# A change to a kernel

A Trainium2 kernel in Tile for eight cores. Each change is traced through the code before it is run; then its result is given, and at the end why.

## The inputs

From the reference program:

~~~python
kernel_name = 'mk_xattn_ffn_d1_seqx_r4_bb3742'
~~~

The reference program's inputs, by name, type and shape, before any split over the cores:

~~~text
x: bfloat16 [4, 512, 512]
ctx_512: bfloat16 [4, 512, 128]
L0_xattn_W0: bfloat16 [8, 128, 64]
L0_xattn_a_self0: bfloat16 [8, 64]
L0_xattn_a_neigh0: bfloat16 [8, 64]
L0_xattn_b0: bfloat16 [8, 64]
L0_xattn_W1: bfloat16 [8, 512, 64]
L0_xattn_a_self1: bfloat16 [8, 64]
L0_xattn_a_neigh1: bfloat16 [8, 64]
L0_xattn_b1: bfloat16 [8, 64]
L0_ffn_gate_w: bfloat16 [16, 512]
L0_ffn_expert_up_w: bfloat16 [16, 704, 512]
L0_ffn_expert_down_w: bfloat16 [16, 512, 352]
L0_ffn_shared_up_w: bfloat16 [1408, 512]
L0_ffn_shared_down_w: bfloat16 [512, 704]
~~~

## The kernel

This version passes the check below. Parts that the changes do not touch are left out, as marked.

~~~python
import concourse.bass as bass
import concourse.tile as tile
from concourse import mybir
from concourse.masks import make_identity
from contextlib import ExitStack
from concourse.libnrt import PhysicalAddress, get_dma_mask_from_physical, logical_to_physical_core_id
F32 = mybir.dt.float32
BF = mybir.dt.bfloat16
I32 = mybir.dt.int32
U32 = mybir.dt.uint32
ACT = mybir.ActivationFunctionType
ALU = mybir.AluOpType
AX = mybir.AxisListType
GROUPS = [4, 4, 4, 2, 1, 1]
# ... lines 15 to 19 left out
def kernel(tc, ins, outs):
    nc = tc.nc
    x = ins["x"]
    ctx = ins["ctx_512"]
    out = outs[0]
    V = nc.vector
    S = nc.scalar
    T = nc.tensor
    with ExitStack() as es:
        cpool = es.enter_context(tc.sbuf_pool(name="const", bufs=1))
        wpool = es.enter_context(tc.sbuf_pool(name="wts", bufs=1))
        ppool = es.enter_context(tc.sbuf_pool(name="persist", bufs=1))
        psA = es.enter_context(tc.psum_pool(name="psA", bufs=1))
# ... lines 33 to 43 stand in the diff
        xt = gpool.tile([128, 4, 512], BF, name="xt")
        for t in range(4):
            nc.scalar.dma_start(out=xt[:, t, :], in_=x[0, t * 128:(t + 1) * 128, :])
        ctxn = gpool.tile([128, 4, 128], BF, name="ctxn")
        nc.sync.dma_start(out=ctxn[:], in_=ctx[0].rearrange("(c p) f -> p c f", p=128))
        w0 = gpool.tile([128, 8, 64], BF, name="w0")
        nc.sync.dma_start(out=w0[:], in_=ins["L0_xattn_W0"].rearrange("h f o -> f h o"))
        bb = gpool.tile([1, 2, 512], BF, name="bb")
        nc.sync.dma_start(out=bb[:, 0], in_=ins["L0_xattn_b0"].rearrange("h o -> (h o)").unsqueeze(0))
        nc.sync.dma_start(out=bb[:, 1], in_=ins["L0_xattn_b1"].rearrange("h o -> (h o)").unsqueeze(0))
        gwn = gpool.tile([16, 512], BF, name="gwn")
# ... lines 55 to 64 stand in the diff
        nc.sync.dma_start(out=xo[:], in_=x[0, bass.ds(offs, 256), :].rearrange("(t p) d -> p t d", p=128))
        offpe = (nc.tensor.partition_id() % 2) * 256
        su = wpool.tile([128, 4, 1408], BF, name="su")
        sd = wpool.tile([128, 6, 512], BF, name="sd")
        nc.sync.dma_start_transpose(out=su[:], in_=ins["L0_ffn_shared_up_w"][:, :])
        for i in range(2):
            nc.sync.dma_start_transpose(out=sd[:, 3 * i:3 * i + 2, :], in_=ins["L0_ffn_shared_down_w"][:, 352 * i:352 * i + 256])
            nc.sync.dma_start_transpose(out=sd[:, 3 * i + 2:3 * i + 3, :], in_=ins["L0_ffn_shared_down_w"][:, 352 * i + 224:352 * i + 352])
        eus, eds, where = [], [], []
        uw, dw = ins["L0_ffn_expert_up_w"], ins["L0_ffn_expert_down_w"]
        def load_group(pool, gi):
            e0 = sum(GROUPS[:gi])
            k = GROUPS[gi]
            eu = pool.tile([128, 4, k * 704], BF, name=f"eu{gi}")
            ed = pool.tile([128, 3, k * 512], BF, name=f"ed{gi}")
            nc.sync.dma_start_transpose(out=eu[:], in_=uw[e0:e0 + k].rearrange("e h d -> (e h) d"))
            dv = dw[e0:e0 + k].rearrange("e d h -> (e d) h")
            nc.sync.dma_start_transpose(out=ed[:, 0:2, :], in_=dv[:, 0:256])
            nc.sync.dma_start_transpose(out=ed[:, 2:3, :], in_=dv[:, 224:352])
            eus.append(eu)
            eds.append(ed)
            where.extend((gi, j) for j in range(k))
        for gi in range(2):
            load_group(wpool, gi)
        zz = cpool.tile([128, 512], BF, name="zz")
        nc.gpsimd.memset(zz[:], 0.0)
        ident = cpool.tile([128, 128], BF, name="ident")
# ... lines 92 to 99 stand in the diff
        nc.gpsimd.affine_select(out=triu[:], in_=ones[:], pattern=[[1, 128]], compare_op=ALU.is_gt,
                                fill=0.0, base=0, channel_multiplier=-1)
        iota1 = cpool.tile([128, 256], BF, name="iota1")
        nc.gpsimd.iota(iota1[:], [[1, 256]], base=1, channel_multiplier=0, allow_small_or_imprecise_dtypes=True)
        iota16 = cpool.tile([128, 16], F32, name="iota16")
        nc.gpsimd.iota(iota16[:], [[1, 16]], base=0, channel_multiplier=0, allow_small_or_imprecise_dtypes=True)
        m32 = cpool.tile([128, 1], F32, name="m32")
        nc.gpsimd.memset(m32[:], 1.0)
        nc.gpsimd.memset(m32[0:32], 0.0)
        low = cpool.tile([128, 4, 4], F32, name="low")
        nc.gpsimd.memset(low[:], 1.0)
        nc.gpsimd.affine_select(out=low[:], in_=low[:], pattern=[[1, 4], [-1, 4]], compare_op=ALU.is_gt,
                                fill=0.0, base=0, channel_multiplier=0)
        y = ppool.tile([128, 2, 512], F32, name="y")
        xn = ppool.tile([128, 2, 512], BF, name="xn")
        xnT = ppool.tile([128, 4, 256], BF, name="xnT")
        posm = ppool.tile([128, 2, 16], F32, name="posm")
        cw = ppool.tile([128, 2, 16], F32, name="cw")
        ci = ppool.tile([1, 2, 16], I32, name="ci")
        sgu = [ppool.tile([128, 3, 2, 256], BF, name=f"sgu{k}") for k in range(2)]
        xgs = [ppool.tile([128, 4, 256], BF, name=f"xg{k}") for k in range(2)]
# ... lines 121 to 399 stand in the diff
            ms = tpool.tile([128, 2, 16], F32, name="ms")
            V.tensor_tensor(out=ms[:].rearrange("p t (g k) -> p (t g) k", g=4), in0=rank[:].unsqueeze(2).to_broadcast([128, 8, 4]),
                            in1=v[:].rearrange("p t (g k) -> p (t g) k", g=4), op=ALU.add)
            em = tpool.tile([128, 2, 8], F32, name="em")
            ei = tpool.tile([128, 2, 8], U32, name="ei")
            for t in range(2):
                V.max(out=em[:, t], in_=ms[:, t])
            for t in range(2):
                V.max_index(out=ei[:, t], in_max=em[:, t], in_values=ms[:, t])
            eif = tpool.tile([128, 2, 4], F32, name="eif")
            V.tensor_copy(eif[:], ei[:, :, 0:4])
# ... lines 411 to 445 stand in the diff
                V.memset(eps[:], 1e-5)
                Mb = sp.tile([128, 512], F32, name="Mb")
                ee = sp.tile([128, 512], F32, name="ee")
                e2 = sp.tile([128, 512], F32, name="e2")
                al = sp.tile([128, 512], BF, name="al")
                alT = sp.tile([128, 4, 128], BF, name="alT")
                aB = sp.tile([128, 2, 512], BF, name="aB")
                at = sp.tile([128, 2, 4, 8], F32, name="at")
                atT = sp.tile([8, 512], F32, name="atT")
                srow = sp.tile([8, 8, 128], F32, name="srow")
                V.memset(srow[:], 1.0)
                nc.gpsimd.affine_select(out=srow[:], in_=srow[:], pattern=[[-1, 8], [0, 128]], compare_op=ALU.is_equal,
                                        fill=0.0, base=0, channel_multiplier=1)
                st = sp.tile([128, 6], F32, name="st_s")
                ms4 = sp.tile([128, 4, 2], F32, name="ms4")
                small = sp.tile([128, 4], F32, name="small")
                r1 = sp.tile([128, 64], F32, name="r1")
# ... lines 463 to 469 stand in the diff
                S.activation(out=ms4[:, :, 1], in_=ms4[:, :, 1], func=ACT.Sqrt, bias=eps[:])
                V.reciprocal(ms4[:, :, 1], ms4[:, :, 1])
                feat, xT = oh, ohT
                pa, pb, pc = U[0][:].rearrange("p a b -> p (a b)"), U[1][:].rearrange("p a b -> p (a b)"), U[2][:].rearrange("p a b -> p (a b)")
                for l in range(2):
                    for k, nm in enumerate(("self", "neigh")):
                        nc.gpsimd.dma_start(out=aB[:, k], in_=ins[f"L0_xattn_a_{nm}{l}"].rearrange("h o -> (h o)").unsqueeze(0).to_broadcast([128, 512]))
                    with tc.For_i(0, 4) as mc:
                        for c in range(1 if l == 0 else 4):
                            src = ctxn[:, bass.ds(mc, 1), :].rearrange("p a b -> p (a b)") if l == 0 else h[:, bass.ds(mc, 1), c, :].rearrange("p a b -> p (a b)")
# ... lines 480 to 493 left out
                    with tc.For_i(0, 4) as t:
# ... lines 495 to 498 left out
                        with tc.For_i(0, 8) as hd:
# ... lines 500 to 510 left out
                            for c in range(4):
                                T.matmul(pb[:, c * 128:(c + 1) * 128], lhsT=al[:, c * 128:(c + 1) * 128], rhs=ident[:], start=True, stop=True)
                            V.tensor_copy(alT[:].rearrange("p a b -> p (a b)"), pb)
                            po = pc[:, 0:64]
                            T.matmul(po, lhsT=ones[0:1, :], rhs=bb[:, l, bass.ds(hd * 64, 64)], start=True, stop=False)
                            for c in range(4):
                                T.matmul(po, lhsT=alT[:, c, :], rhs=feat[:, c, bass.ds(hd * 64, 64)], start=False, stop=(c == 3))
                            S.activation(out=r1[:], in_=po, func=ACT.Relu, scale=-1.0)
                            S.activation(out=r1[:], in_=r1[:], func=ACT.Exp, scale=-1.0)
                            if l == 0:
                                V.scalar_tensor_tensor(out=h[:, bass.ds(t, 1), :, bass.ds(hd * 16, 16)].rearrange("q a c p -> q (a p) c"),
# ... lines 522 to 556 stand in the diff
            S.activation(out=fa(sg), in_=fa(U[c][:, 0, :]), func=ACT.Silu)
            if c == 2:
                S.activation(out=fa(uc), in_=fa(U[c][:, 1, :]), func=ACT.Copy, scale=m32[:])
# ... lines 560 to 574 stand in the diff
                    T.matmul(acc[t][:], lhsT=a[:, c, t * 128:(t + 1) * 128], rhs=sd[:, 3 * i + c, :],
                             start=(i == 0 and c == 0), stop=False, skip_group_check=True)
        def reg(eng, which, e, idx):
            hi = 512 if which else 256
            _, (r,) = nc.values_load_multi_w_load_instructions(
                ci[0:1, which, e:e + 1], engines=[eng.engine], min_val=1, max_val=hi,
                skip_runtime_bounds_check_because="counts of 256 tokens, clamped to at least 1 where they are made")
# ... lines 582 to 612 left out
        def eup(e, pr):
            n_pe = pr[0]
            n_act = reg(S, 0, e, 2 * e)
            gi, j = where[e]
# ... lines 617 to 627 left out
        def edown(e, a):
            gi, j = where[e]
# ... lines 630 to 636 left out
            S.copy(yy[:, 0], b1[:])
            for c in range(3):
                T.matmul(b2[:].shape_from_register(m_pe), lhsT=a[:, c, 128:256],
                         rhs=w[:, c, j * 512:(j + 1) * 512].shape_from_register(m_pe), start=(c == 0), stop=(c == 2))
            S.activation(out=yy[:, 1].shape_from_register(m_act), in_=b2[:].shape_from_register(m_act), func=ACT.Copy)
            return m_pe
        def scat(e, m_pe, PT):
            yy = yys[e % 2]
            for t in range(2):
# ... lines 646 to 657 stand in the diff
            a = eup(e, pr)
            pr = nxt
            nPT = gather(e + 1, pr) if e < 15 else None
            if late is not None:
                scat(*late)
            if e < 14:
# ... lines 664 to 689 left out
~~~

## The check

Each version is built for the chip and then run in the instruction-level simulator with its race detector on. The run must end, and the outputs must be finite and agree with the reference within bounds. A version can fail by a data race, a semaphore race, a deadlock, NaN or inf, wrong values, a read of memory that it has not written, or a refusal by the build. The simulator fills memory that was never written with NaN and refuses most reads of bytes that still belong to an earlier tile. Tile gives a tile its slot at its first write; tiles of one tag take their slots in the order in which the code first writes them, while other ready work may be reordered; a deadlock over slots is found when the kernel is built.

## Change 1, to the kernel above

~~~diff
--- before.py
+++ after.py
@@ -33,11 +33,7 @@
         acc = [psA.tile([128, 512], F32, name=f"acc{t}") for t in range(2)]
         U = [psA.tile([128, 2, 256], F32, name=f"U{c}") for c in range(3)]
         M = [psA.tile([128, 512], F32, name=f"M{k}") for k in range(3)]
-        gbanks = [u[:].rearrange("p a b -> p (a b)") for u in U] + [m[:] for m in M]
-        gcount = [0]
-        def gbank():
-            gcount[0] += 1
-            return gbanks[(gcount[0] - 1) % 6]
+        fp = es.enter_context(tc.sbuf_pool(name="ffn", bufs=2))
         ges = ExitStack()
         gpool = ges.enter_context(tc.sbuf_pool(name="gat", bufs=1))
         tpool = ges.enter_context(tc.sbuf_pool(name="tmp", bufs=2))
@@ -55,10 +51,10 @@
         nc.sync.dma_start(out=gwn[:], in_=ins["L0_ffn_gate_w"][:, :])
         w1 = gpool.tile([128, 8, 4, 64], BF, name="w1")
         nc.sync.dma_start(out=w1[:], in_=ins["L0_xattn_W1"].rearrange("h (p c) o -> p h c o", c=4))
-        av = gpool.tile([8, 2, 2, 64], BF, name="av")
+        av = gpool.tile([32, 64], BF, name="av")
         for l in range(2):
             for k, nm in enumerate(("self", "neigh")):
-                nc.scalar.dma_start(out=av[:, l, k, :], in_=ins[f"L0_xattn_a_{nm}{l}"][:, :])
+                nc.sync.dma_start(out=av[16 * l + 8 * k:16 * l + 8 * k + 8, :], in_=ins[f"L0_xattn_a_{nm}{l}"][:, :])
         pid = nc.sync.partition_id()
         offs = (pid % 2) * 256
         xo = ppool.tile([128, 2, 512], BF, name="xo")
@@ -92,8 +88,6 @@
         make_identity(nc, ident[:])
         ones = cpool.tile([128, 128], BF, name="ones")
         nc.gpsimd.memset(ones[:], 1.0)
-        onesf = cpool.tile([1, 128], F32, name="onesf")
-        nc.gpsimd.memset(onesf[:], 1.0)
         identf = cpool.tile([128, 128], F32, name="identf")
         nc.gpsimd.tensor_copy(identf[:], ident[:])
         triu = cpool.tile([128, 128], BF, name="triu")
@@ -121,279 +115,281 @@
         Ps = [ppool.tile([128, 2, 256], BF, name=f"P{k}") for k in range(2)]
         yys = [ppool.tile([128, 2, 512], BF, name=f"yy{k}") for k in range(2)]
         for k in range(2):
-            nc.gpsimd.memset(sgu[k][:], 0.0)
-            nc.gpsimd.memset(xgs[k][:], 0.0)
-            nc.gpsimd.memset(Ps[k][:], 0.0)
-            nc.gpsimd.memset(yys[k][:, 1], 0.0)
+            V.memset(sgu[k][:], 0.0)
+            V.memset(xgs[k][:], 0.0)
+            V.memset(Ps[k][:], 0.0)
+            V.memset(yys[k][:, 1], 0.0)
+        onesc = cpool.tile([128, 1], F32, name="onesc")
+        V.memset(onesc[:], 1.0)
+        mhalf = cpool.tile([128, 1], F32, name="mhalf")
+        V.memset(mhalf[:], -0.5)
+        ones32 = gpool.tile([32, 128], F32, name="ones32")
+        V.memset(ones32[:], 1.0)
+        blk = gpool.tile([128, 2, 128], F32, name="blk")
+        V.memset(blk[:], 0.0)
+        V.memset(blk[0:64, 0, :], 1.0)
+        V.memset(blk[64:128, 1, :], 1.0)
+        asel0 = gpool.tile([32, 16], F32, name="asel0")
+        nc.gpsimd.memset(asel0[:], 0.0)
+        for base in (0, -8):
+            nc.gpsimd.affine_select(out=asel0[:].rearrange("p (a l j) -> p a l j", a=2, l=2), in_=asel0[:].rearrange("p (a l j) -> p a l j", a=2, l=2),
+                                    pattern=[[-1, 2], [-16, 2], [-2, 4]], compare_op=ALU.not_equal, fill=1.0, base=base, channel_multiplier=1)
         oh = gpool.tile([128, 4, 512], BF, name="oh")
         ohT = gpool.tile([128, 4, 512], BF, name="ohT")
         zT = gpool.tile([128, 512], BF, name="zT")
         h = gpool.tile([128, 4, 4, 128], BF, name="h")
         gT = gpool.tile([128, 4, 256], BF, name="gT")
-        gw = gpool.tile([128, 4, 16], F32, name="gw")
         gwb = gpool.tile([128, 4, 16], BF, name="gwb")
-        csb = gpool.tile([128, 16], F32, name="csb")
+        mx8 = gpool.tile([128, 4, 8], F32, name="mx8")
+        cnt = gpool.tile([128, 4], F32, name="cnt")
+        rc = gpool.tile([128, 4], F32, name="rc")
+        dg = gpool.tile([128, 4, 128], BF, name="dg")
+        rel = [gpool.tile([128, 512], F32, name=f"rel{t}") for t in range(4)]
+        e1 = [gpool.tile([128, 512], F32, name=f"e1_{t}") for t in range(2)]
+        wsq = gpool.tile([128, 4, 8, 64], BF, name="wsq")
+        w0sq = gpool.tile([128, 512], BF, name="w0sq")
+        asq = gpool.tile([32, 64], F32, name="asq")
+        an = gpool.tile([32, 1], F32, name="an")
+        asel = gpool.tile([32, 16], F32, name="asel")
+        wx = gpool.tile([128, 8], F32, name="wx")
+        aw = gpool.tile([128, 16], F32, name="aw")
+        kk = gpool.tile([128, 1], F32, name="kk")
         junk = gpool.tile([128, 512], BF, name="junk")
-        xm4 = gpool.tile([128, 4], F32, name="xm4")
+        junkv = gpool.tile([128, 512], BF, name="junkv")
         xs2 = gpool.tile([128, 4], F32, name="xs2")
-        ssq = gpool.tile([128, 2, 4], F32, name="ssq")
-        viol = gpool.tile([128, 2], F32, name="viol")
+        Lc = gpool.tile([128, 16], F32, name="Lc")
+        Rc = gpool.tile([128, 16], F32, name="Rc")
+        cm = gpool.tile([128, 16], F32, name="cm")
+        flf = gpool.tile([1, 1], F32, name="flf")
         flag = gpool.tile([1, 1], I32, name="flag")
+        s1 = gpool.tile([128, 2], F32, name="s1")
+        nmean = gpool.tile([128, 2], F32, name="nmean")
+        var2 = gpool.tile([128, 2], F32, name="var2")
+        ve = gpool.tile([128, 2], F32, name="ve")
+        rs = gpool.tile([128, 2], F32, name="rs")
+        G = nc.gpsimd
+        def bank_(x_):
+            return x_[:].rearrange("p a b -> p (a b)") if len(x_.shape) == 3 else x_[:]
         def warm(n):
             for _ in range(n):
                 T.matmul(acc[1][:], lhsT=zz[:, 0:128], rhs=zz[:], start=True, stop=True)
-        def elu_act(ps):
-            r = tpool.tile([128, 512], F32, name="elu_r")
-            S.activation(out=r[:], in_=ps, func=ACT.Relu, scale=-1.0)
-            S.activation(out=r[:], in_=r[:], func=ACT.Exp, scale=-1.0)
-            return r
+        def gate(ap):
+            T.matmul(acc[1][0:1, 0:1], lhsT=ap, rhs=ap, start=True, stop=True)
         ms_ = tc.manual_schedule(engines={mybir.EngineType.PE, mybir.EngineType.Activation, mybir.EngineType.DVE, mybir.EngineType.Pool})
         es.enter_context(ms_)
-        dgs, zps, hps, rel = {}, {}, {}, {}
+        OC = [0, 128, 224]
+        bB = [U[0], U[1], U[0], U[1]]
+        bD = [M[0], M[1], M[2], acc[0]]
         def stA(t):
-            mx = tpool.tile([128, 8], F32, name="mx")
-            V.max(out=mx[:], in_=xt[:, t, :])
-            nc.gpsimd.tensor_copy(xm4[:, t:t + 1], mx[:, 0:1])
-            cnt = tpool.tile([128, 1], F32, name="cnt")
-            V.tensor_scalar(out=oh[:, t, :], in0=xt[:, t, :], scalar1=mx[:, 0:1], scalar2=0.0,
-                            op0=ALU.is_equal, op1=ALU.add, accum_out=cnt[:])
-            rc = tpool.tile([128, 1], F32, name="rc")
-            V.reciprocal(rc[:], cnt[:])
-            dg = tpool.tile([128, 128], BF, name="dg")
-            V.tensor_scalar(out=dg[:], in0=ident[:], scalar1=rc[:], scalar2=None, op0=ALU.mult)
-            dgs[t] = dg
+            V.max(out=mx8[:, t, :], in_=xt[:, t, :])
+            V.tensor_scalar(out=oh[:, t, :], in0=xt[:, t, :], scalar1=mx8[:, t, 0:1], scalar2=0.0,
+                            op0=ALU.is_equal, op1=ALU.add, accum_out=cnt[:, t:t + 1])
+            V.reciprocal(rc[:, t:t + 1], cnt[:, t:t + 1])
+            V.tensor_scalar(out=dg[:, t, :], in0=ident[:], scalar1=rc[:, t:t + 1], scalar2=None, op0=ALU.mult)
         def stB(t):
-            b = gbank()
+            b = bank_(bB[t])
             for c in range(4):
-                T.matmul(b[:, c * 128:(c + 1) * 128], lhsT=oh[:, t, c * 128:(c + 1) * 128], rhs=dgs[t][:], start=True, stop=True)
+                T.matmul(b[:, c * 128:(c + 1) * 128], lhsT=oh[:, t, c * 128:(c + 1) * 128], rhs=dg[:, t, :], start=True, stop=True)
             S.copy(ohT[:, :, t * 128:(t + 1) * 128], b.rearrange("p (a b) -> p a b", a=4))
         def stC(t):
-            b = gbank()
+            b = bank_(U[2])
             for c in range(4):
                 T.matmul(b[:, 0:128], lhsT=ctxn[:, c, :], rhs=ohT[:, c, t * 128:(t + 1) * 128], start=(c == 0), stop=(c == 3))
             V.tensor_copy(zT[:, t * 128:(t + 1) * 128], b[:, 0:128])
+        def elu_act(r, ps):
+            S.activation(out=r[:], in_=ps, func=ACT.Relu, scale=-1.0)
+            S.activation(out=r[:], in_=r[:], func=ACT.Exp, scale=-1.0)
+        def stD0(t):
+            T.matmul(bD[t][:], lhsT=ones[0:1, :], rhs=bb[:, 0], start=True, stop=False)
         def stD(t):
-            b = gbank()
-            T.matmul(b, lhsT=ones[0:1, :], rhs=bb[:, 0], start=True, stop=False)
-            T.matmul(b, lhsT=zT[:, t * 128:(t + 1) * 128], rhs=w0[:].rearrange("p h o -> p (h o)"), start=False, stop=True)
-            rel[t] = (elu_act(b), b)
+            T.matmul(bD[t][:], lhsT=zT[:, t * 128:(t + 1) * 128], rhs=w0[:].rearrange("p h o -> p (h o)"), start=False, stop=True)
+            elu_act(rel[t], bD[t][:])
         def stE(t):
-            r, b = rel[t]
-            V.scalar_tensor_tensor(out=h[:, t].rearrange("q c p -> q p c"), in0=r[:].rearrange("q (p c) -> q p c", c=4),
-                                   scalar=-1.0, in1=b.rearrange("q (p c) -> q p c", c=4), op0=ALU.add, op1=ALU.max)
-        for t in range(4):
+            V.scalar_tensor_tensor(out=h[:, t].rearrange("q c p -> q p c"), in0=rel[t][:].rearrange("q (p c) -> q p c", c=4),
+                                   scalar=-1.0, in1=bD[t][:].rearrange("q (p c) -> q p c", c=4), op0=ALU.add, op1=ALU.max)
+        def sqx(t):
             S.activation(out=junk[:], in_=xt[:, t, :], func=ACT.Square, accum_out=xs2[:, t:t + 1])
-        warm(14)
+        def sqh(c, dve):
+            hc = h[:, c].rearrange("q c p -> q (c p)")
+            if dve:
+                V.scalar_tensor_tensor(out=junkv[:], in0=hc, scalar=1.0, in1=hc, op0=ALU.mult, op1=ALU.mult, accum_out=Rc[:, 12 + c:13 + c])
+            else:
+                S.activation(out=junk[:], in_=hc, func=ACT.Square, accum_out=Rc[:, 12 + c:13 + c])
+        gp = [bank_(U[0]), bank_(U[1])]
+        def agg(c):
+            for f in range(4):
+                T.matmul(gp[f // 2][:, (f % 2) * 256:(f % 2 + 1) * 256], lhsT=h[:, c, f, :], rhs=ohT[:, c, bass.ds(offpe, 256)],
+                         start=(c == 0 and f % 2 == 0), stop=(c == 3), skip_group_check=True)
+        half_ = gpool.tile([128, 4, 256], F32, name="half_")
+        p1 = gpool.tile([128, 4], F32, name="p1")
+        p2 = gpool.tile([128, 4], F32, name="p2")
+        def fold(w_):
+            if w_ == 256:
+                G.tensor_tensor(out=half_[:], in0=xt[:, :, 0:256], in1=xt[:, :, 256:512], op=ALU.add)
+            else:
+                G.tensor_tensor(out=half_[:, :, 0:w_], in0=half_[:, :, 0:w_], in1=half_[:, :, w_:2 * w_], op=ALU.add)
+        def pool_x():
+            fold(256)
+            fold(128)
+            w0f = w0[:].rearrange("p h o -> p (h o)")
+            G.tensor_tensor(out=w0sq[:], in0=w0f, in1=w0f, op=ALU.mult)
+            w1f = w1[:].rearrange("p h c o -> p c h o")
+            for c in range(4):
+                G.tensor_tensor(out=wsq[:, c], in0=w1f[:, c], in1=w1f[:, c], op=ALU.mult)
+            for w_ in (64, 32, 16, 8, 4, 2, 1):
+                fold(w_)
+            G.tensor_scalar(out=p1[:], in0=half_[:, :, 0], scalar1=1.0 / 512, scalar2=None, op0=ALU.mult)
+            G.tensor_tensor(out=p2[:], in0=mx8[:, :, 0], in1=p1[:], op=ALU.subtract)
+            G.tensor_tensor(out=p1[:], in0=p1[:], in1=p1[:], op=ALU.mult)
+            G.tensor_tensor(out=Lc[:, 0:4], in0=p2[:], in1=p2[:], op=ALU.mult)
+            G.tensor_tensor(out=Lc[:, 4:8], in0=mx8[:, :, 0], in1=mx8[:, :, 0], op=ALU.mult)
+            G.tensor_scalar(out=Rc[:, 4:8], in0=Lc[:, 0:4], scalar1=2.0 ** -14, scalar2=None, op0=ALU.mult)
+            G.tensor_scalar(out=xs2[:], in0=xs2[:], scalar1=1.0001 / 512, scalar2=None, op0=ALU.mult)
+            G.tensor_tensor(out=p1[:], in0=xs2[:], in1=p1[:], op=ALU.subtract)
+            G.tensor_scalar(out=Rc[:, 0:4], in0=p1[:], scalar1=3.7, scalar2=3.7e-5, op0=ALU.mult, op1=ALU.add)
+        bw = bank_(U[2])
+        def norms():
+            for j in range(4):
+                T.matmul(bw[:, 256 + j:257 + j], lhsT=w0sq[:, j * 128:(j + 1) * 128], rhs=ones[:, 0:1], start=True, stop=True, skip_group_check=True)
+            for j in range(4):
+                for c in range(4):
+                    T.matmul(bw[:, 260 + j:261 + j], lhsT=wsq[:, c, 2 * j:2 * j + 2, :].rearrange("p a b -> p (a b)"), rhs=ones[:, 0:1],
+                             start=(c == 0), stop=(c == 3), skip_group_check=True)
+        def norms_b():
+            V.tensor_copy(wx[:], bw[:, 256:264])
+            V.tensor_scalar(out=asel[:], in0=asel0[:], scalar1=an[:], scalar2=None, op0=ALU.mult)
+            T.matmul(bw[:, 300:316], lhsT=ones32[:], rhs=asel[:], start=True, stop=True, skip_group_check=True)
+            for k in range(2):
+                T.matmul(bw[:, 320 + 8 * k:328 + 8 * k], lhsT=blk[:, k, :], rhs=wx[:], start=True, stop=True, skip_group_check=True)
+        def norms_c():
+            V.tensor_copy(aw[:], bw[:, 300:316])
+            V.tensor_tensor(out=aw[:], in0=aw[:], in1=bw[:, 320:336], op=ALU.mult)
+            V.tensor_reduce(out=kk[:], in_=aw[:], axis=AX.X, op=ALU.max)
+            V.reciprocal(kk[:], kk[:])
+            V.tensor_scalar(out=Lc[:, 8:16], in0=kk[:].to_broadcast([128, 8]), scalar1=117000.0, scalar2=None, op0=ALU.mult)
+        def verdict():
+            V.tensor_tensor(out=cm[:], in0=Lc[:], in1=Rc[:], op=ALU.is_lt)
+            T.matmul(bw[0:1, 340:356], lhsT=onesc[:], rhs=cm[:], start=True, stop=True, skip_group_check=True)
+            V.tensor_reduce(out=flf[:], in_=bw[0:1, 340:356], axis=AX.X, op=ALU.max)
+            V.tensor_scalar(out=flag[:], in0=flf[:], scalar1=0.0, scalar2=None, op0=ALU.add)
+        S.activation(out=junk[0:1, 0:1], in_=zz[0:1, 0:1], func=ACT.Exp)
+        for c in range(4):
+            S.activation(out=junk[:, 0:128], in_=ctxn[:, c, :], func=ACT.Square, accum_out=Rc[:, 8 + c:9 + c])
+        pool_x()
+        warm(11)
         stA(0)
+        sqx(0)
         stB(0)
         stA(1)
-        warm(1)
+        warm(2)
+        stD0(0)
         stC(0)
         stB(1)
+        sqx(1)
+        stA(2)
         stD(0)
-        stA(2)
+        warm(2)
+        stD0(1)
         stC(1)
         stB(2)
         stD(1)
-        stE(0)
         stA(3)
+        warm(2)
+        stD0(2)
         stC(2)
         stB(3)
         stD(2)
+        warm(1)
+        stD0(3)
+        stE(0)
+        stC(3)
+        b = bank_(U[2])
+        for c in range(4):
+            T.matmul(b[:, 128 + c * 16:128 + (c + 1) * 16], lhsT=gwn[:, c * 128:(c + 1) * 128], rhs=ident[:16, :16], start=True, stop=True)
+        stD(3)
+        S.activation(out=asq[:], in_=av[:], func=ACT.Square, accum_out=an[:])
+        S.copy(gwb[:].rearrange("p a b -> p (a b)"), b[:, 128:192])
         stE(1)
-        stC(3)
-        b = gbank()
-        for c in range(4):
-            T.matmul(b[:, c * 16:(c + 1) * 16], lhsT=gwn[:, c * 128:(c + 1) * 128], rhs=ident[:16, :16], start=True, stop=True)
-        stD(3)
+        agg(0)
+        agg(1)
         stE(2)
-        S.copy(gw[:].rearrange("p a b -> p (a b)"), b[:, 0:64])
-        S.copy(gwb[:].rearrange("p a b -> p (a b)"), b[:, 0:64])
-        wsq = gpool.tile([128, 8, 4, 64], BF, name="wsq")
-        w0sq = gpool.tile([128, 512], BF, name="w0sq")
-        asq = gpool.tile([8, 2, 128], F32, name="asq")
-        an2 = gpool.tile([8, 2], F32, name="an2")
-        wn2 = gpool.tile([1, 2, 8], F32, name="wn2")
-        kk = gpool.tile([1, 2], F32, name="kk")
-        kb = gpool.tile([128, 2], F32, name="kb")
-        S.activation(out=wsq[:].rearrange("p h c o -> p (h c o)"), in_=w1[:].rearrange("p h c o -> p (h c o)"), func=ACT.Square)
-        S.activation(out=w0sq[:], in_=w0[:].rearrange("p h o -> p (h o)"), func=ACT.Square)
-        S.activation(out=asq[:].rearrange("p l f -> p (l f)"), in_=av[:].rearrange("p l k o -> p (l k o)"), func=ACT.Square)
-        for c in range(4):
-            S.activation(out=junk[:, 0:128], in_=ctxn[:, c, :], func=ACT.Square, accum_out=ssq[:, 0, c:c + 1])
-        bw = [gbank(), gbank()]
-        def norms():
-            T.matmul(bw[0][0:1, :], lhsT=ones[:, 0:1], rhs=w0sq[:], start=True, stop=True)
-            for c in range(4):
-                T.matmul(bw[1][0:1, :].rearrange("p (h o) -> p h o", o=64), lhsT=ones[:, 0:1], rhs=wsq[:, :, c, :], start=(c == 0), stop=(c == 3))
-            for l in range(2):
-                V.tensor_reduce(out=wn2[:, l], in_=bw[l][0:1, :].rearrange("p (h o) -> p h o", o=64), axis=AX.X, op=ALU.add)
-            V.tensor_reduce(out=an2[:], in_=asq[:], axis=AX.X, op=ALU.add)
-        def check1():
-            b = gbank()
-            for l in range(2):
-                T.matmul(b[0:1, 8 * l:8 * l + 8], lhsT=an2[:, l:l + 1], rhs=identf[0:8, 0:8], start=True, stop=True)
-            V.tensor_tensor(out=wn2[:].rearrange("p l h -> p (l h)"), in0=wn2[:].rearrange("p l h -> p (l h)"), in1=b[0:1, 0:16], op=ALU.mult)
-            V.tensor_reduce(out=kk[:], in_=wn2[:], axis=AX.X, op=ALU.max)
-            return b
-        def check1b(b):
-            T.matmul(b[:, 16:18], lhsT=onesf[:], rhs=kk[:], start=True, stop=True)
-            V.tensor_copy(kb[:], b[:, 16:18])
-        def check2():
-            bnd = tpool.tile([128, 2, 4], F32, name="bnd")
-            V.tensor_tensor(out=bnd[:], in0=ssq[:], in1=kb[:].unsqueeze(2).to_broadcast([128, 2, 4]), op=ALU.mult)
-            yield
-            V.tensor_tensor(out=cl[:], in0=cl[:], in1=cr[:], op=ALU.is_lt)
-            yield
-            V.tensor_reduce(out=viol[:, 1:2], in_=bnd[:].rearrange("p l t -> p (l t)"), axis=AX.X, op=ALU.max)
-            yield
-            V.tensor_reduce(out=viol[:, 0:1], in_=cl[:].rearrange("p k t -> p (k t)"), axis=AX.X, op=ALU.add)
-            yield
-            V.tensor_scalar(out=viol[:, 1:2], in0=viol[:, 1:2], scalar1=117000.0, scalar2=viol[:, 0:1], op0=ALU.is_gt, op1=ALU.add)
-            b = gbank()
-            T.matmul(b[0:1, 32:33], lhsT=viol[:, 1:2], rhs=onesc[:], start=True, stop=True)
-            yield
-            yield
-            yield
-            V.tensor_scalar(out=flag[:], in0=b[0:1, 32:33], scalar1=0.0, scalar2=None, op0=ALU.add)
-        onesc = gpool.tile([128, 1], F32, name="onesc")
-        G = nc.gpsimd
-        G.memset(onesc[:], 1.0)
-        p1 = gpool.tile([128, 4], F32, name="p1")
-        p2 = gpool.tile([128, 4], F32, name="p2")
-        cl = gpool.tile([128, 2, 4], F32, name="cl")
-        cr = gpool.tile([128, 2, 4], F32, name="cr")
-        half_ = gpool.tile([128, 4, 256], F32, name="half_")
-        G.tensor_tensor(out=half_[:], in0=xt[:, :, 0:256], in1=xt[:, :, 256:512], op=ALU.add)
-        w_ = 128
-        while w_ >= 1:
-            G.tensor_tensor(out=half_[:, :, 0:w_], in0=half_[:, :, 0:w_], in1=half_[:, :, w_:2 * w_], op=ALU.add)
-            w_ //= 2
-        xs1 = half_[:, :, 0]
-        G.tensor_scalar(out=p1[:], in0=xs1, scalar1=1.0 / 512, scalar2=None, op0=ALU.mult)
-        G.tensor_tensor(out=p2[:], in0=xm4[:], in1=p1[:], op=ALU.subtract)
-        G.tensor_tensor(out=p1[:], in0=p1[:], in1=p1[:], op=ALU.mult)
-        G.tensor_scalar(out=xs2[:], in0=xs2[:], scalar1=1.0001 / 512, scalar2=None, op0=ALU.mult)
-        G.tensor_tensor(out=p1[:], in0=xs2[:], in1=p1[:], op=ALU.subtract)
-        G.tensor_scalar(out=cr[:, 0], in0=p1[:], scalar1=3.7, scalar2=3.7e-5, op0=ALU.mult, op1=ALU.add)
-        G.tensor_tensor(out=cl[:, 0], in0=p2[:], in1=p2[:], op=ALU.mult)
-        G.tensor_tensor(out=cl[:, 1], in0=xm4[:], in1=xm4[:], op=ALU.mult)
-        G.tensor_scalar(out=cr[:, 1], in0=cl[:, 0], scalar1=2.0 ** -14, scalar2=None, op0=ALU.mult)
-        gp = [gbank(), gbank()]
-        for c in range(4):
-            if c == 3:
-                stE(3)
-            for f in range(4):
-                T.matmul(gp[f // 2][:, (f % 2) * 256:(f % 2 + 1) * 256], lhsT=h[:, c, f, :], rhs=ohT[:, c, bass.ds(offpe, 256)],
-                         start=(c == 0 and f % 2 == 0), stop=(c == 3), skip_group_check=True)
-        for f in range(2):
-            (S.copy if f else V.tensor_copy)(gT[:, 2 * f:2 * f + 2, :].rearrange("p a b -> p (a b)"), gp[f])
-        b = gbank()
-        for c in range(4):
-            T.matmul(b[:, 0:16], lhsT=ones[:], rhs=gwb[:, c, :], start=(c == 0), stop=(c == 3))
-        S.copy(csb[:], b[:, 0:16])
-        for c in range(4):
-            S.activation(out=junk[:].rearrange("q (c p) -> q c p", c=4), in_=h[:, c], func=ACT.Square, accum_out=ssq[:, 1, c:c + 1])
+        agg(2)
         norms()
-        bk = check1()
-        ops_ = [gbank(), gbank()]
+        stE(3)
+        sqx(2)
+        sqh(0, False)
+        agg(3)
+        ops_ = [M[2][:], acc[0][:]]
         for t in range(2):
             T.matmul(ops_[t], lhsT=ones[0:1, :], rhs=bb[:, 1], start=True, stop=False)
-        mv = tpool.tile([128, 2, 2], F32, name="mv")
-        ve = tpool.tile([128, 2], F32, name="ve")
-        rs = tpool.tile([128, 2], F32, name="rs")
-        sh = tpool.tile([128, 2], I32, name="sh")
-        q = tpool.tile([128, 2], F32, name="q")
-        u = tpool.tile([128, 2, 2], F32, name="u")
-        nmean = tpool.tile([128, 2], F32, name="nmean")
-        nb = tpool.tile([128, 2], F32, name="nb")
-        v = tpool.tile([128, 2, 16], F32, name="v")
-        rb = gbank()
-        raws = [rb[:, 0:16], rb[:, 16:32]]
-        yTs = []
-        def l1a(t):
+        for t in range(2):
+            for f in range(2):
+                (S.copy if f else V.tensor_copy)(gT[:, 2 * f:2 * f + 2, t * 128:(t + 1) * 128],
+                                                 gp[f].rearrange("p (a b) -> p a b", a=2)[:, :, t * 128:(t + 1) * 128])
+        sqx(3)
+        for t in range(2):
             for f in range(4):
                 T.matmul(ops_[t].rearrange("q (h o) -> q h o", o=64), lhsT=gT[:, f, t * 128:(t + 1) * 128], rhs=w1[:, :, f, :], start=False, stop=(f == 3))
-            r = elu_act(ops_[t])
-            e1 = tpool.tile([128, 512], F32, name="e1")
-            V.scalar_tensor_tensor(out=e1[:], in0=r[:], scalar=-1.0, in1=ops_[t], op0=ALU.add, op1=ALU.max)
-            V.tensor_tensor(out=y[:, t, :], in0=e1[:], in1=xo[:, t, :], op=ALU.add)
-            st = tpool.tile([128, 6], F32, name="st")
-            V.bn_stats(out=st[:], in_=y[:, t, :])
-            V.bn_aggr(out=mv[:, t], in_=st[:])
-        def l1b(t):
-            yp = gbank()
-            for c in range(4):
-                T.transpose(yp[:, c * 128:(c + 1) * 128], y[:, t, c * 128:(c + 1) * 128], identf[:])
-            yT = tpool.tile([128, 4, 128], F32, name="yT")
-            S.copy(yT[:].rearrange("p a b -> p (a b)"), yp)
-            yTs.append(yT)
-        def l1c(t):
-            raw = raws[t]
-            for c in range(4):
-                T.matmul(raw, lhsT=yTs[t][:, c, :], rhs=gw[:, c, :], start=(c == 0), stop=(c == 3))
-        l1a(0)
-        check1b(bk)
-        l1a(1)
-        warm(2)
-        l1b(0)
-        warm(6)
-        l1b(1)
-        l1c(0)
-        warm(3)
-        l1c(1)
-        def newton(fill):
-            V.tensor_scalar(out=nmean[:], in0=mv[:, :, 0], scalar1=-1.0, scalar2=None, op0=ALU.mult)
-            next(fill, None)
-            V.tensor_scalar(out=ve[:], in0=mv[:, :, 1], scalar1=1e-5, scalar2=None, op0=ALU.add)
-            next(fill, None)
-            V.tensor_scalar(out=sh[:], in0=ve[:].bitcast(I32), scalar1=1, scalar2=None, op0=ALU.logical_shift_right)
-            next(fill, None)
-            V.tensor_scalar(out=rs[:].bitcast(I32), in0=sh[:], scalar1=-1.0, scalar2=float(0x5f3759df), op0=ALU.mult, op1=ALU.add)
-            next(fill, None)
-            V.tensor_tensor(out=q[:], in0=rs[:], in1=rs[:], op=ALU.mult)
-            next(fill, None)
-            V.tensor_tensor(out=q[:], in0=q[:], in1=ve[:], op=ALU.mult)
-            next(fill, None)
-            V.scalar_tensor_tensor(out=u[:, :, 0], in0=q[:], scalar=3.0, in1=rs[:], op0=ALU.subtract, op1=ALU.mult)
-            next(fill, None)
-            V.tensor_tensor(out=q[:], in0=u[:, :, 0], in1=u[:, :, 0], op=ALU.mult)
-            next(fill, None)
-            V.tensor_tensor(out=q[:], in0=q[:], in1=ve[:], op=ALU.mult)
-            next(fill, None)
-            V.scalar_tensor_tensor(out=u[:, :, 1], in0=q[:], scalar=12.0, in1=u[:, :, 0], op0=ALU.subtract, op1=ALU.mult)
-            next(fill, None)
-            V.tensor_scalar(out=rs[:], in0=u[:, :, 1], scalar1=0.0625, scalar2=None, op0=ALU.mult)
-            next(fill, None)
-            V.tensor_tensor(out=nb[:], in0=nmean[:], in1=rs[:], op=ALU.mult)
-            next(fill, None)
-            for _ in fill:
-                pass
-        def post(raws):
-            for t in range(2):
-                V.scalar_tensor_tensor(out=v[:, t], in0=csb[:], scalar=nmean[:, t:t + 1], in1=raws[t], op0=ALU.mult, op1=ALU.add)
-            S.activation(out=xn[:, 0, :], in_=y[:, 0, :], func=ACT.Identity, scale=rs[:, 0:1], bias=nb[:, 0:1])
-            V.tensor_scalar(out=xn[:, 1, :], in0=y[:, 1, :], scalar1=rs[:, 1:2], scalar2=nb[:, 1:2], op0=ALU.mult, op1=ALU.add)
+            elu_act(rel[t], ops_[t])
+            if t == 0:
+                norms_b()
+        norms_c()
+        for c in range(1, 4):
+            sqh(c, True)
+        verdict()
+        def out1(t, in0, op0, sc, in1, op1):
+            V.scalar_tensor_tensor(out=y[:, t, :], in0=in0, scalar=sc, in1=in1, op0=op0, op1=op1, accum_out=s1[:, t:t + 1])
+            V.tensor_scalar(out=nmean[:, t:t + 1], in0=s1[:, t:t + 1], scalar1=-1.0 / 512, scalar2=None, op0=ALU.mult)
+        for t in range(2):
+            V.scalar_tensor_tensor(out=e1[t][:], in0=rel[t][:], scalar=-1.0, in1=ops_[t], op0=ALU.add, op1=ALU.max)
+            out1(t, e1[t][:], ALU.mult, 1.0, xo[:, t, :], ALU.add)
+        def finish_norm():
+            for t in range(2):
+                S.activation(out=junk[:], in_=y[:, t, :], func=ACT.Square, bias=nmean[:, t:t + 1], accum_out=var2[:, t:t + 1])
+            S.activation(out=junk[0:1, 0:1], in_=zz[0:1, 0:1], func=ACT.Silu)
+            for t in range(2):
+                gate(nmean[:, t:t + 1])
+                warm(4)
+                G.tensor_scalar(out=ve[:, t:t + 1], in0=var2[:, t:t + 1], scalar1=1.0 / 512, scalar2=1e-5, op0=ALU.mult, op1=ALU.add)
+                G.tensor_tensor(out=rs[:, t:t + 1], in0=ve[:, t:t + 1], in1=mhalf[:], op=ALU.pow)
+                V.tensor_scalar(out=xn[:, t, :], in0=y[:, t, :], scalar1=nmean[:, t:t + 1], scalar2=rs[:, t:t + 1], op0=ALU.add, op1=ALU.mult)
+            gate(var2[:, 1:2])
             warm(3)
             for t in range(2):
-                b = gbank()
+                b = bank_(M[t])
                 for c in range(4):
                     T.matmul(b[:, c * 128:(c + 1) * 128], lhsT=xn[:, t, c * 128:(c + 1) * 128], rhs=ident[:], start=True, stop=True)
-                S.copy(xnT[:, :, t * 128:(t + 1) * 128], b.rearrange("p (a b) -> p a b", a=4))
+                bv = b.rearrange("p (a b) -> p a b", a=4)
+                if t == 0:
+                    S.copy(xnT[:, :, 0:128], bv)
+                else:
+                    S.copy(xnT[:, 0:2, 128:256], bv[:, 0:2])
+                    V.tensor_copy(xnT[:, 2:4, 128:256], bv[:, 2:4])
+        vP = M[2][:, 0:32].rearrange("p (t e) -> p t e", t=2)
+        v = tpool.tile([128, 2, 16], F32, name="v")
+        s = tpool.tile([128, 2, 16], F32, name="s")
+        mask = tpool.tile([128, 2, 16], BF, name="mask")
+        vm = tpool.tile([128, 2], F32, name="vm")
+        def routing():
+            for t in range(2):
+                for c in range(4):
+                    T.matmul(vP[:, t, :], lhsT=xnT[:, c, t * 128:(t + 1) * 128], rhs=gwb[:, c, :], start=(c == 0), stop=(c == 3))
+            V.tensor_copy(v[:], vP)
             gs = tpool.tile([128, 2, 4], F32, name="gs")
             V.tensor_reduce(out=gs[:], in_=v[:].rearrange("p t (g k) -> p t g k", g=4), axis=AX.X, op=ALU.max)
             ga = gs[:].unsqueeze(2).to_broadcast([128, 2, 4, 4])
             gb = gs[:].unsqueeze(3).to_broadcast([128, 2, 4, 4])
             g1 = tpool.tile([128, 2, 4, 4], F32, name="g1")
             g2 = tpool.tile([128, 2, 4, 4], F32, name="g2")
-            vm = tpool.tile([128, 2], F32, name="vm")
+            V.tensor_tensor(out=g2[:], in0=ga, in1=gb, op=ALU.is_ge)
+            V.tensor_reduce(out=vm[:], in_=gs[:], axis=AX.X, op=ALU.max)
+            V.tensor_tensor(out=g1[:], in0=ga, in1=gb, op=ALU.is_gt)
+            V.tensor_tensor(out=g2[:], in0=g2[:], in1=low[:].unsqueeze(1).to_broadcast([128, 2, 4, 4]), op=ALU.mult)
             nm = tpool.tile([128, 2], F32, name="nm")
-            V.tensor_tensor(out=g2[:], in0=ga, in1=gb, op=ALU.is_ge)
-            V.tensor_tensor(out=g1[:], in0=ga, in1=gb, op=ALU.is_gt)
-            V.tensor_reduce(out=vm[:], in_=gs[:], axis=AX.X, op=ALU.max)
-            V.tensor_tensor(out=g2[:], in0=g2[:], in1=low[:].unsqueeze(1).to_broadcast([128, 2, 4, 4]), op=ALU.mult)
-            V.scalar_tensor_tensor(out=nm[:], in0=vm[:], scalar=-1.0, in1=rs[:], op0=ALU.mult, op1=ALU.mult)
+            V.tensor_scalar(out=nm[:], in0=vm[:], scalar1=-0.5, scalar2=None, op0=ALU.mult)
             V.tensor_tensor(out=g1[:], in0=g1[:], in1=g2[:], op=ALU.max)
+            for t in range(2):
+                S.activation(out=s[:, t], in_=v[:, t], func=ACT.Tanh, scale=0.5, bias=nm[:, t:t + 1])
             rank = tpool.tile([128, 8], F32, name="rank")
             V.tensor_reduce(out=rank[:], in_=g1[:].rearrange("p t g k -> p (t g) k"), axis=AX.X, op=ALU.add)
             V.tensor_scalar(out=rank[:], in0=rank[:], scalar1=2.0, scalar2=-1e30, op0=ALU.is_ge, op1=ALU.mult)
@@ -411,35 +407,34 @@
             ohe = tpool.tile([128, 2, 4, 16], F32, name="ohe")
             V.tensor_tensor(out=ohe[:].rearrange("p t k e -> p (t k) e"), in0=iota16[:].unsqueeze(1).to_broadcast([128, 8, 16]),
                             in1=eif[:].rearrange("p t k -> p (t k)").unsqueeze(2).to_broadcast([128, 8, 16]), op=ALU.is_equal)
-            mask = tpool.tile([128, 2, 16], BF, name="mask")
             with nc.allow_low_precision("0/1 values"):
                 V.tensor_reduce(out=mask[:], in_=ohe[:].rearrange("p t k e -> p t e k"), axis=AX.X, op=ALU.add)
-            s = tpool.tile([128, 2, 16], F32, name="s")
+        def slots():
+            pos = M[0][:, 0:32].rearrange("p (t e) -> p t e", t=2)
+            ncp = M[1][0:1, 0:16]
+            T.matmul(pos[:, 0, :], lhsT=triu[:], rhs=mask[:, 0], start=True, stop=True)
+            T.matmul(pos[:, 1, :], lhsT=ones[:], rhs=mask[:, 0], start=True, stop=False)
+            T.matmul(pos[:, 1, :], lhsT=triu[:], rhs=mask[:, 1], start=False, stop=True)
+            for t in range(2):
+                T.matmul(ncp, lhsT=ones[:, 0:1], rhs=mask[:, t], start=(t == 0), stop=(t == 1))
+            V.scalar_tensor_tensor(out=posm[:], in0=pos, scalar=1.0, in1=mask[:], op0=ALU.add, op1=ALU.mult)
+            c2 = tpool.tile([1, 16], F32, name="c2")
+            V.tensor_scalar(out=ci[:, 0], in0=ncp, scalar1=1.0, scalar2=None, op0=ALU.max)
+            V.tensor_scalar(out=c2[:], in0=ncp, scalar1=128.0, scalar2=511.0, op0=ALU.is_gt, op1=ALU.mult)
+            V.tensor_scalar(out=ci[:, 1], in0=c2[:], scalar1=1.0, scalar2=None, op0=ALU.add)
+        def weights():
+            den = tpool.tile([128, 2, 16], F32, name="den")
             Z = tpool.tile([128, 2], F32, name="Z")
-            for t in range(2):
-                S.activation(out=s[:, t], in_=v[:, t], func=ACT.Exp, scale=rs[:, t:t + 1], bias=nm[:, t:t + 1], accum_out=Z[:, t:t + 1])
-            pos = M[2][:, 0:32].rearrange("p (t e) -> p t e", t=2)
-            ncp = M[1][0:1, 0:16]
-            def slots():
-                T.matmul(pos[:, 0, :], lhsT=triu[:], rhs=mask[:, 0], start=True, stop=True)
-                T.matmul(pos[:, 1, :], lhsT=ones[:], rhs=mask[:, 0], start=True, stop=False)
-                T.matmul(pos[:, 1, :], lhsT=triu[:], rhs=mask[:, 1], start=False, stop=True)
-                for t in range(2):
-                    T.matmul(ncp, lhsT=ones[:, 0:1], rhs=mask[:, t], start=(t == 0), stop=(t == 1))
-                V.scalar_tensor_tensor(out=posm[:], in0=pos, scalar=1.0, in1=mask[:], op0=ALU.add, op1=ALU.mult)
-                c2 = tpool.tile([1, 16], F32, name="c2")
-                V.tensor_scalar(out=ci[:, 0], in0=ncp, scalar1=1.0, scalar2=None, op0=ALU.max)
-                V.tensor_scalar(out=c2[:], in0=ncp, scalar1=128.0, scalar2=511.0, op0=ALU.is_gt, op1=ALU.mult)
-                V.tensor_scalar(out=ci[:, 1], in0=c2[:], scalar1=1.0, scalar2=None, op0=ALU.add)
-                wsum = tpool.tile([128, 2], F32, name="wsum")
-                V.tensor_tensor(out=cw[:], in0=s[:], in1=mask[:], op=ALU.mult)
-                V.tensor_reduce(out=wsum[:], in_=cw[:], axis=AX.X, op=ALU.add)
-                V.scalar_tensor_tensor(out=wsum[:], in0=Z[:], scalar=1e-20, in1=wsum[:], op0=ALU.mult, op1=ALU.add)
-                V.reciprocal(wsum[:], wsum[:])
-                V.tensor_tensor(out=cw[:], in0=cw[:], in1=wsum[:].unsqueeze(2).to_broadcast([128, 2, 16]), op=ALU.mult)
-            warm(4)
-            slots()
-        newton(check2())
+            wsum = tpool.tile([128, 2], F32, name="wsum")
+            V.tensor_scalar(out=den[:], in0=s[:], scalar1=-1.0, scalar2=1.0, op0=ALU.mult, op1=ALU.add)
+            V.reciprocal(den[:], den[:])
+            V.scalar_tensor_tensor(out=s[:], in0=s[:], scalar=1.0, in1=den[:], op0=ALU.add, op1=ALU.mult)
+            V.tensor_tensor(out=cw[:], in0=s[:], in1=mask[:], op=ALU.mult)
+            V.tensor_reduce(out=Z[:], in_=s[:], axis=AX.X, op=ALU.add)
+            V.tensor_reduce(out=wsum[:], in_=cw[:], axis=AX.X, op=ALU.add)
+            V.scalar_tensor_tensor(out=wsum[:], in0=Z[:], scalar=1e-20, in1=wsum[:], op0=ALU.mult, op1=ALU.add)
+            V.reciprocal(wsum[:], wsum[:])
+            V.tensor_tensor(out=cw[:], in0=cw[:], in1=wsum[:].unsqueeze(2).to_broadcast([128, 2, 16]), op=ALU.mult)
         def slow():
             with tc.sbuf_pool(name="slow", bufs=1) as sp:
                 eps = sp.tile([128, 1], F32, name="eps")
@@ -463,7 +458,7 @@
                 small8 = sp.tile([128, 8], F32, name="small8")
                 mst = sp.tile([128, 2], F32, name="mst")
                 sr1 = sp.tile([8, 128], F32, name="sr1")
-                hv = h[:].rearrange("q t c p -> q t (c p)")
+                vf = sp.tile([128, 4, 512], F32, name="vf")
                 with tc.For_i(0, 4) as t:
                     V.bn_stats(out=st[:], in_=xt[:, bass.ds(t, 1), :].rearrange("p a b -> p (a b)"))
                     V.bn_aggr(out=ms4[:, bass.ds(t, 1)].rearrange("p a b -> p (a b)"), in_=st[:])
@@ -522,35 +517,21 @@
                                                        in0=r1[:].rearrange("q (p c) -> q p c", c=4), scalar=-1.0,
                                                        in1=po.rearrange("q (p c) -> q p c", c=4), op0=ALU.add, op1=ALU.max)
                             else:
-                                V.scalar_tensor_tensor(out=hv[:, bass.ds(t, 1), bass.ds(hd * 64, 64)].rearrange("q a f -> q (a f)"),
+                                V.scalar_tensor_tensor(out=vf[:, bass.ds(t, 1), bass.ds(hd * 64, 64)].rearrange("q a f -> q (a f)"),
                                                        in0=r1[:], scalar=-1.0, in1=po, op0=ALU.add, op1=ALU.max)
                 offv = (nc.vector.partition_id() % 2) * 2
                 for t in range(2):
-                    V.tensor_tensor(out=y[:, t, :].unsqueeze(1), in0=hv[:, bass.ds(offv + t, 1), :], in1=xo[:, t, :].unsqueeze(1), op=ALU.add)
-                    V.bn_stats(out=st[:], in_=y[:, t, :])
-                    V.bn_aggr(out=mv[:, t], in_=st[:])
-                    yp = (pa, pb)[t]
-                    for c in range(4):
-                        T.transpose(yp[:, c * 128:(c + 1) * 128], y[:, t, c * 128:(c + 1) * 128], identf[:])
-                    S.copy(yTs[t][:].rearrange("p a b -> p (a b)"), yp)
-                for t in range(2):
-                    l1c(t)
-                newton(iter(()))
+                    out1(t, vf[:, bass.ds(offv + t, 1), :].rearrange("q a f -> q (a f)"), ALU.mult, 1.0, xo[:, t, :], ALU.add)
         fl = nc.values_load(flag[0:1, 0:1], engines=[mybir.EngineType.PE, mybir.EngineType.Activation, mybir.EngineType.DVE, mybir.EngineType.Pool, mybir.EngineType.SP],
                             skip_runtime_bounds_check_because="compared with zero only")
         with tc.If(fl > 0):
             slow()
-        post(raws)
-        ges.close()
-        wpool2 = es.enter_context(tc.sbuf_pool(name="wts2", bufs=1, reuse_waits="tile"))
-        for gi in range(2, len(GROUPS)):
-            load_group(wpool2, gi)
-        fp = es.enter_context(tc.sbuf_pool(name="ffn", bufs=2))
+        finish_norm()
+        routing()
         mi = [0]
         def bank():
             mi[0] += 1
             return M[mi[0] % 3]
-        OC = [0, 128, 224]
         def glu(c, a, par, rA=None):
             sg, uc = sgu[par][:, c, 0, :], sgu[par][:, c, 1, :]
             fa = (lambda ap: ap.shape_from_register(rA)) if rA is not None else (lambda ap: ap)
@@ -560,15 +541,13 @@
             else:
                 S.activation(out=fa(uc), in_=fa(U[c][:, 1, :]), func=ACT.Copy)
             V.tensor_tensor(out=a[:, c], in0=sg, in1=uc, op=ALU.mult)
-        def sup(i):
-            a = fp.tile([128, 3, 256], BF, name="a")
-            for c in range(3):
+        def sup(i, a, cs):
+            for c in cs:
                 for gu in range(2):
                     r0 = 352 * i + OC[c] + 704 * gu
                     for d in range(4):
                         T.matmul(U[c][:, gu, :], lhsT=su[:, d, r0:r0 + 128], rhs=xnT[:, d, :], start=(d == 0), stop=(d == 3))
                 glu(c, a, i)
-            return a
         def sdown(i, a):
             for t in range(2):
                 for c in range(3):
@@ -646,12 +625,20 @@
                 T.matmul(acc[t][:], lhsT=PT[:, 0, t * 128:(t + 1) * 128], rhs=yy[:, 0], start=False, stop=False, skip_group_check=True)
                 T.matmul(acc[t][:].shape_from_register(m_pe), lhsT=PT[:, 1, t * 128:(t + 1) * 128],
                          rhs=yy[:, 1].shape_from_register(m_pe), start=False, stop=(e == 15), skip_group_check=True)
-        a0 = sup(0)
+        as_ = [fp.tile([128, 3, 256], BF, name="a") for _ in range(2)]
+        sup(0, as_[0], (0, 1, 2))
+        sup(1, as_[1], (0,))
+        slots()
+        weights()
+        ges.close()
+        wpool2 = es.enter_context(tc.sbuf_pool(name="wts2", bufs=1, reuse_waits="tile"))
+        for gi in range(2, len(GROUPS)):
+            load_group(wpool2, gi)
+        sup(1, as_[1], (1, 2))
         pr = prep(0)
-        a1 = sup(1)
-        sdown(0, a0)
+        sdown(0, as_[0])
         PT = gather(0, pr)
-        sdown(1, a1)
+        sdown(1, as_[1])
         nxt = prep(1)
         late = None
         for e in range(16):
~~~

### Trace

1. Hunks in order.
 - The PSUM rotation `gbank` goes; pool `ffn` (bufs=2) opens before `gat`.
 - `av` becomes `[32, 64]`, filled by four DMAs on the sync queue.
 - `onesf` goes.
 - The large hunk moves the zeroing memsets to Vector. It adds `onesc`, `mhalf`, `ones32`, `blk` and `asel0`, and makes per-step tiles persistent: `mx8`, `cnt`, `rc`, `dg`, `rel`, `e1`. It names PSUM banks by hand: `bB` on U[0]/U[1], stC and `bw` on U[2], `bD` on M[0..2] and acc[0].
 - The same hunk wraps the Pool statistics in `pool_x()` and turns the bound check into `norms`, `norms_b`, `norms_c` and `verdict`. It computes the norm with Pool `pow`, and routing from `xnT` in M[2].
 - Routing weights come from Tanh. `slots()` and `weights()` are separate functions.
 - In `slow()`, `hv` becomes the new tile `vf`, and `out1` replaces the statistics code.
 - `sup` takes its tile and a chunk list; `ges.close()` and the wts2 loads move later.

2. `av`. The destination start is 16*l + 8*k: 0, 8, 16, 24, eight rows each. All 32 rows have a writer before `S.activation(out=asq[:], in_=av[:], ..., accum_out=an[:])`. Base 0 of `asel0` selects p = a + 16l + 2j, giving rows 0 to 7 and 16 to 23; base -8 gives rows 8 to 15 and 24 to 31. `asel0` is memset first. This place is closed.

3. PSUM banks in the front stage. `stB(0)` writes U[0], `stB(1)` U[1], `stB(2)` U[0] again after the `S.copy` of stB(0). `stD0(t)` opens M[0], M[1], M[2] and acc[0] with `start=True`, and `stD(t)` closes the group in the same bank with no other group there between. `warm` and `gate` write acc[1] only. Are the gate logits in U[2] columns 128:192 hurt by a clearing matmul? By the Trainium skill's PSUM page `first_mm` clears bits, not data, and these four outputs are single-matmul groups, so nothing is lost. `norms()` later writes 256:264 in sequential groups. Closed.

4. `agg`. With c == 0, f == 0 the start clears U[0]; f == 1 has no start and overwrites columns 256:512, whose bits are clear. f == 2 and 3 repeat this in U[1]. c == 1, 2 add, and c == 3 ends the groups. `norms()` falls between agg(2) and agg(3), but it touches U[2], another bank. `ops_` reuses M[2] and acc[0] after stE(2) and stE(3) have been written. Tile orders those reads before the new start. No fault here.

5. The moved statistics: who writes each operand before `pool_x()` reads it? The call order printed is:
 - `S.activation(out=junk[0:1, 0:1], ...)`
 - four Square activations into `Rc[:, 8 + c:9 + c]`
 - `pool_x()`
 - `warm(11)`
 - `stA(0)`
 - `sqx(0)`, and so on.

 `pool_x` is a plain function with no `yield`, so its whole body is traced at the call.

6. Its first part by hand. `fold(256)` reads `xt`, filled by the four scalar-queue DMAs above, and writes `half_`. `fold(128)` reads `half_[:, :, 0:256]`, all written. `w0sq` and `wsq` read `w0` and `w1`, both loaded. The folds 64 to 1 halve to column 0. `p1` is half_[:, :, 0] / 512. All of these have writers.

7. Next comes `G.tensor_tensor(out=p2[:], in0=mx8[:, :, 0], in1=p1[:], op=ALU.subtract)`. `mx8` is `gpool.tile([128, 4, 8], F32, name="mx8")`. Its only writer is `V.max(out=mx8[:, t, :], in_=xt[:, t, :])` in `stA(t)`. stA(0), stA(1), stA(2) and stA(3) are all called after `pool_x()`. No memset covers `mx8`.

8. `xs2` has the same shape of question. `G.tensor_scalar(out=xs2[:], in0=xs2[:], scalar1=1.0001 / 512, ...)` reads it. Its writers are `accum_out=xs2[:, t:t + 1]` in `sqx(t)`; sqx(0) and sqx(1) come after the call, and sqx(2) and sqx(3) come after `norms()`. In the version before, the four Square activations and all four stA calls stood above the Pool block.

9. Could the dependency tracking close this? Read-after-write edges come from the access history while instructions are traced, so a read is tied to writers already traced. At step 7 there are none for `mx8`. The later `V.max` meets the Pool read as an earlier reader and must wait for it: the edge runs the wrong way. Could the scheduler move the Pool read later? `tc.manual_schedule` names Pool, DVE, Activation and PE, and nothing printed ties the read to a later write; the recorded order forbids `V.max` from overtaking it. So no schedule gives the read valid bytes.

10. What the read meets. The bytes of `mx8` have never been written as this tile; a tile has its slot only from its first write, which has not happened. The simulator's memory holds NaN there, and this read of bytes without a write under that name is refused. If it were allowed, the NaN would flow through `p2` to `Lc[:, 0:4]` and `Lc[:, 4:8]`, and `xs2` to `Rc[:, 0:4]`, making the flag meaningless.

11. Remaining places, briefly. `half_` and `p1` are defined before the call. `Lc[:, 8:16]` comes from `norms_c`; `Rc[:, 12:16]` from `sqh(0, False)` and `sqh(1..3, True)`, so `verdict` has all 16 columns nominally covered. `kk`, `wx` and `aw` are written before their reads. `var2` and `nmean` precede the Pool `pow` in `finish_norm`. `mask` and `s` are written in `routing()` before `slots()` and `weights()`. `vf` is filled by the slow loop over t and hd before `out1`. In slow, `ms4` and the left-out lines cannot be checked for `hv` or `onesf`. The tail lines print no other orphan read. A space total cannot be formed from the printed tiles.

12. Weighing. The reads of `mx8` and `xs2` in `pool_x()` precede every write in the code's own order, on every schedule and on every core. They come early, ahead of anything the routing or experts do. A refusal while building, for a tile read before it has a slot, is the nearest alternative, and NaN downstream the next. The forecast is a failure by a read of memory never written.

Verdict before the run: it reads memory that it has not written, or goes out of bounds (chance of passing: 4 in 100).

### Result

The version read memory that it had not written, or went out of bounds.

~~~text
concourse.bass_interp.WorkerFailure: Worker process crashed during simulation: 1 (exit code 1), 2 (exit code 1), 3 (exit code 1), 4 (exit code 1), 5 (exit code 1), 6 (exit code 1), 7 (exit code 1), 8 (exit code 1)
Worker 1 raised RuntimeError: Attempt to read data for sbuf tensor mx8_236 (id: 54) accessed memory that's uninitialized
(The other workers' errors are in this exception's `raised`, and on stderr.)
~~~

## Trying a fix

Steps 7 and 8 found this fault. Worker 1 names `mx8_236`, the `mx8` of step 7, read by `pool_x()` ahead of every `V.max`. The in-place read of `xs2` is the same slip. Both need their tail after `stA(3)` and `sqx(3)`, yet before `verdict()`.

~~~diff
--- before.py
+++ after.py
@@ -240,4 +240,5 @@
                 fold(w_)
             G.tensor_scalar(out=p1[:], in0=half_[:, :, 0], scalar1=1.0 / 512, scalar2=None, op0=ALU.mult)
+        def pool_y():
             G.tensor_tensor(out=p2[:], in0=mx8[:, :, 0], in1=p1[:], op=ALU.subtract)
             G.tensor_tensor(out=p1[:], in0=p1[:], in1=p1[:], op=ALU.mult)
@@ -328,4 +329,5 @@
                                                  gp[f].rearrange("p (a b) -> p a b", a=2)[:, :, t * 128:(t + 1) * 128])
         sqx(3)
+        pool_y()
         for t in range(2):
             for f in range(4):
~~~

The folds and squares stay early, while `pool_y()` now follows all four writers of `mx8` and of `xs2`, and precedes the comparison of `Lc` with `Rc`. No tile or byte is added, and Pool has no printed work between that needs another order. The risk lies in faults that the early stop hid: the left-out slow lines, the precision of the new norm and the Tanh weights. These leave a moderate doubt. Chance of passing: 80 in 100.

The patched version passed the check.

The pass confirms the order: the tail that reads `mx8` and `xs2` now follows `stA(3)` and `sqx(3)`. This cures the fault, with no wait beyond the true dependencies. The folds, the squares and the `p1` scaling keep their early place; only the tail gives it up. The first five lines of `pool_y()`, from `p2` to `Rc[:, 4:8]`, do not read `xs2` and could stand right after `stA(3)`; only the last three need `sqx(3)`. The patched version was not run on a chip.

## Why change 1 failed

Dependencies come from accesses already traced, so a read placed ahead of its writer gets no wait on it, and the later write waits for the read instead. The rule that decides the case is the stated check: most reads of never-written memory are refused, and this Pool read of `mx8` is one of them. Before the change the Pool block stood below all four `stA` calls and read `xm4`, copied inside `stA`. A chip would be harmed: stale SBUF bytes would enter the comparison behind `flag`, which chooses whether `slow()` runs (not run).

The trace in hindsight. Steps 5, 7, 8 and 9 decided it and hold. The read of `xs2` before `sqx(0)` to `sqx(3)` is a second fault that the earlier stop masked; the patched version has neither.

Step 10 is false in "the NaN would flow through `p2` to `Lc[:, 0:4]` and `Lc[:, 4:8]`": `p2` feeds only `Lc[:, 0:4]` of the two, while `Lc[:, 4:8]` is `mx8` times `mx8`.

Step 1 is false in that the hunk "adds" `onesc`: the tile stood in `gpool`, set on Pool, and the change moves it to `cpool`, set on Vector. Step 3 is false in calling U[2] columns 128:192 the gate logits: they are the transposed gate weights, copied to `gwb`; the logits are made later, in M[2]. Neither slip touches the cause.

Step 11 left `hv` and `onesf` in the left-out slow lines and the space total open; the patched version's pass shows that none of them refuses the build.

To carry over. When inline statements are gathered into a function and its call is moved up, check for every operand in the body that the writing call is traced before the new call site, here `stA` and `sqx` before `pool_x()`.
